# A change to a kernel

A Trainium2 kernel in raw Bass. Each change is traced through the code before it is run; then its result is given, and at the end why.

## The inputs

From the reference program:

~~~python
kernel_name = 'mk_flamingo_gated_d2_seqx_r4_7173f2'
~~~

The reference program's inputs, by name, type and shape:

~~~text
x: float32 [16, 128, 256]
ctx_1024: float32 [16, 128, 256]
mask_Bx1xS2_bk0: bool [16, 1, 128]
g_xattn: float32 [2]
g_ffn: float32 [2]
L0_ffn_Wg: float32 [256, 8]
L0_ffn_W_in: float32 [8, 256, 1024]
L0_ffn_W_out: float32 [8, 512, 256]
L1_xattn_Wq: float32 [256, 256]
L1_xattn_bq: float32 [256]
L1_xattn_Wk: float32 [256, 256]
L1_xattn_bk: float32 [256]
L1_xattn_Wv: float32 [256, 256]
L1_xattn_bv: float32 [256]
L1_ffn_gate_w: float32 [8, 256]
L1_ffn_w1: float32 [8, 256, 1024]
L1_ffn_w2: float32 [8, 1024, 256]
~~~

## The kernel

This version passes the check below. Parts that the changes do not touch are left out, as marked.

~~~python
import math
from contextlib import ExitStack
import numpy as np
import concourse.bass as bass
from concourse import mybir
ALU = mybir.AluOpType
ACT = mybir.ActivationFunctionType
AX = mybir.AxisListType
F32 = mybir.dt.float32
F32R = mybir.dt.float32r
BF16 = mybir.dt.bfloat16
I32 = mybir.dt.int32
U32 = mybir.dt.uint32
U8 = mybir.dt.uint8
P = 128
NB, S, D = 16, 128, 256
T = NB * S
DC = D // P
E, K = 8, 2
QB = 4
NQ = NB // QB
QN = QB * P
NG = K * NB
# ... lines 24 to 31 left out
NA = max(TILES0, TILES1 + 1)
# ... lines 33 to 71 left out
def build(nc, x, ctxt, mask, g_xattn, g_ffn, wg0, w_in, w_out, wq, bq, wk, bk, wvT, bv, wg1T, w1, w2, cf_d, out):
    with ExitStack() as ctx:
        def sb(name, shape, dt=F32):
            return ctx.enter_context(nc.sbuf_tensor(name, shape, dt))
        def sem(name):
            return ctx.enter_context(nc.semaphore(name))
        xn_rows = [nc.dram_tensor(f"xn_rows{layer}", [T, D], F32) for layer in (0, 1)]
        y_rows = [nc.dram_tensor(f"y_rows{layer}", [K * T + NA * P, D], F32) for layer in (0, 1)]
        cf = sb("cf", [P, CF_W])
        cb = sb("cb", [P, 3 * P], BF16)
        xs = sb("xs", [P, NB, D])
        cx = sb("cx", [P, NB, D])
        gT = sb("gT", [P, DC, T])
        vv = sb("vv", [P, NB, D])
        xn = sb("xn", [P, 2, QB, D])
        xT = sb("xT", [P, DC, QN])
        h1 = flat(xT[:, :, :])
        raw = sb("raw", [P, WIN + WOUT1])
        cx2 = raw[:, 0:2 * QB * D].rearrange("p (n b d) -> p n b d", n=2, b=QB)
# ... lines 91 to 93 left out
        bias_at = flat(cx[:, 0:NB // 2, :])
        xg = sb("xg", [P, 2 * CT, D])
        ys = sb("ys", [P, 2 * CT, D])
        mask8 = sb("mask8", [P, NB * S], U8)
        wqkv = sb("wqkv", [P, 3, DC, D])
        bqk = sb("bqk", [P, 2, DC])
        bvb = sb("bvb", [P, D])
        wg = sb("wg", [P, 2, DC, E])
# ... lines 102 to 111 stand in the diff
        top = sb("top", [P, NB, 8])
        topi = sb("topi", [P, NB, 8], U32)
        eidx = sb("eidx", [P, NG])
        oh = sb("oh", [P, E, NG], BF16)
# ... lines 116 to 119 left out
        rr = sb("rr", [P, 4, NB])
# ... lines 121 to 129 left out
        gates = [sb(f"gates{layer}", [P, NG]) for layer in (0, 1)]
# ... lines 131 to 135 left out
        def context_at(name, q):
            at = {"cT": (raw[:, WIN + WOUT0:WIN + WOUT0 + DC * QN], flat(ys[:, QB:2 * QB, :]))[q % 2],
                  "cT again": (raw[:, WIN + WOUT0:WIN + WOUT0 + DC * QN], flat(xT[:, :, :]),
                               flat(xn[:, 1]), flat(xT[:, :, :]))[q]}[name]
# ... lines 140 to 143 left out
        xn0 = [at[:, 0:QB * D].rearrange("p (b d) -> p b d", b=QB) for at in (xflat, ring)]
        prb, pT = (xflat[:, n * QN:(n + 1) * QN].rearrange("p (b s) -> p b s", b=QB) for n in range(2))
# ... lines 146 to 148 left out
        PA, PB, PC, PD = psum("PA"), psum("PB"), psum("PC"), psum("PD")
        def c(name):
            return cf[:, CF[name][0]:CF[name][1]]
        ident, decay = c("ident"), c("decay")
        before, ones_b, iota_b = (cb[:, a:b] for a, b in (CB["before"], CB["ones"], CB["iota"]))
        def tiles_of(pair):
            return range(2 * pair, min(2 * pair + 2, CT))
        def bank0(pair):
            return PB[:, pair % 2, 0:len(tiles_of(pair)) * D].rearrange("p (t c n) -> p t c n", c=DC, n=P)
        def pair_at(x, pair):
            at = tiles_of(pair)
            return x[:, :, at[0] * P:(at[-1] + 1) * P].rearrange("p c (t n) -> p t c n", n=P)
# ... lines 161 to 171 stand in the diff
        zero_ready, zero_out = sem("zero_ready"), sem("zero_out")
        sq_ready, ret_done, ret_used = sem("sq_ready"), sem("ret_done"), sem("ret_used")
        evac_ready, evac_done = sem("evac_ready"), sem("evac_done")
        v_ready = sem("v_ready")
        var_ready, sd_ready = sem("var_ready"), sem("sd_ready")
        coef_ready, xn0_ready, wide_ready, pad_ready = (sem(n) for n in (
            "coef_ready", "xn0_ready", "wide_ready", "pad_ready"))
        xn_ready, lg_done, tanh_ready = sem("xn_ready"), sem("lg_done"), sem("tanh_ready")
        xn_out0 = [sem("xn_out0a"), sem("xn_out0b")]
        xn_out1 = sem("xn_out1")
        chain = sem("dve_chain")
        e_arg, e_ready = sem("e_arg"), sem("e_ready")
        oh_ready, rank_done, map_ready, map_done = (sem(n) for n in ("oh_ready", "rank_done", "map_ready", "map_done"))
        oha_ready, part_ready, group_ready = sem("oha_ready"), sem("part_ready"), sem("group_ready")
        rows_ready = sem("rows_ready")
        win_in, wout_in = [[sem(f"{n}{layer}") for layer in (0, 1)] for n in ("win_in", "wout_in")]
        win_hi, win_lo, wout_hi, wout_lo = [[sem(f"{n}{layer}") for layer in (0, 1)] for n in (
            "win_hi", "win_lo", "wout_hi", "wout_lo")]
        g0_in = [sem(f"g0_in{s}") for s in range(2 * CT)]
        s0_out = [sem(f"s0_out{s}") for s in range(2 * CT)]
# ... lines 192 to 199 stand in the diff
        tab_ready, rows1_back = sem("tab_ready"), sem("rows1_back")
        g1_in = [sem(f"g1_in{p}") for p in range(2)]
        s1_out = [sem(f"s1_out{p}") for p in range(2)]
        xt1_done, xt1_hi, xt1_lo, hid1_done, silu_done = (sem(n) for n in (
            "xt1_done", "xt1_hi", "xt1_lo", "hid1_done", "silu_done"))
        ht1_done, ht1_hi, ht1_lo, y1_done, y1_evac, ys1_free = (sem(n) for n in (
            "ht1_done", "ht1_hi", "ht1_lo", "y1_done", "y1_evac", "ys1_free"))
        fin_ready, fin_out = sem("fin_ready"), sem("fin_out")
        EV1 = {}
        for t in range(NQ + 2):
            for n, q in (("cT", t), ("w", t), ("xT", t - 2), ("gT", t)):
                if 0 <= q < NQ and (n != "w" or t == 0):
                    EV1[n, q] = len(EV1) + 1
        for q in range(NQ):
            for n in ("cT again", "v", "bias"):
# ... lines 215 to 221 stand in the diff
        for t in range(NQ + 2):
            for order, norms in ((VAR, ((0, t), (1, t - 1))), (COEF, ((1, t - 2), (0, t))), (XN, ((1, t - 2),))):
                for n, q in norms:
# ... lines 225 to 231 stand in the diff
        def tiles(dram, row0, n):
            return dram[row0:row0 + n * P, :].rearrange("(b p) d -> p b d", p=P)
        TAB_EXPERT, TAB_SPLIT, TAB_LANDED, TAB_NUMBER = range(4)
        w_in_v = w_in.rearrange("e (c p) f -> e p c f", p=P)
# ... lines 236 to 247 left out
        def _(sp):
            for q in range(NQ):
                sp.dma_start(xs[:, q * QB:(q + 1) * QB, :],
                             x[q * QB:(q + 1) * QB].rearrange("b p d -> p b d")).then_inc(x_in[q], 16)
                if q == 0:
                    sp.dma_start(cf[:, :], cf_d).then_inc(cf_in, 16)
                sp.dma_start(cx[:, q * QB:(q + 1) * QB, :],
                             ctxt[q * QB:(q + 1) * QB].rearrange("b p d -> p b d")).then_inc(ctx_in[q], 16)
                if q == 0:
                    sp.dma_start(gts[:, 0:2], g_xattn.partition_broadcast(P)).then_inc(g_in, 16)
                    sp.dma_start(gts[:, 2:4], g_ffn.partition_broadcast(P)).then_inc(g_in, 16)
                    for n, w in enumerate((wq, wk, wvT)):
                        sp.dma_start(wqkv[:, n, :, :], w.rearrange("(c p) d -> p c d", p=P)).then_inc(small_in, 16)
                    for n, b in enumerate((bq, bk)):
                        sp.dma_start(bqk[:, n, :], b).then_inc(small_in, 16)
                    sp.dma_start(bvb[:, :], bv.partition_broadcast(P)).then_inc(small_in, 16)
                    for n, w in enumerate((wg0, wg1T)):
                        sp.dma_start(wg[:, n, :, :], w.rearrange("(c p) e -> p c e", p=P)).then_inc(small_in, 16)
            sp.dma_start(mask8[:, :], mask.rearrange("b o s -> (b o s)").partition_broadcast(P)).then_inc(mask_in, 16)
            def load(layer, wanted, first):
                src, n = ((w_in_v, w_out_v), (w1_v, w2_v))[layer][1 - first], (DC, (FB0, FB1)[layer])[1 - first]
                dst = raw[:, 0:WIN] if first else raw[:, WIN:WIN + (WOUT0, WOUT1)[layer]]
                sp.dma_start(dst.rearrange("p (c f) -> p c f", c=n), src[wanted])\
                    .then_inc((win_in if first else wout_in)[layer], 16)
            load(0, 0, False)
            sp.wait_ge(zero_ready, 1)
            for n in range(K * NQ):
                sp.dma_start(tiles(y_rows[0], n * QN, QB), ys[:, 0:QB, :]).then_inc(zero_out, 16)
            for q in range(NQ):
                sp.wait_ge(xn_ready, XN[1, q])
                sp.dma_start(tiles(xn_rows[0], q * QN, QB), xn[:, q % 2]).then_inc(xn_out0[q % 2], 16)
            sp.wait_ge(ret_done, NQ)
            load(0, 0, True)
            for e in range(1, E):
                for hi, lo, first in ((win_hi[0], win_lo[0], True), (wout_hi[0], wout_lo[0], False)):
                    parts = DC if first else 1
                    sp.wait_ge(hi, parts * e)
                    sp.wait_ge(lo, parts * e)
# ... lines 286 to 292 stand in the diff
                load(1, 0, first)
            for s in range(2 * CT):
                sp.wait_ge(s0_out[s], 16 * E // 2)
            for t in range(NQ + 3):
                if t < NQ:
                    if t >= 2:
# ... lines 299 to 305 stand in the diff
                changes = sp.value_load(tabi[0:1, TAB_LANDED, bass.ds(j, 1)], min_val=0, max_val=16 * (E + 1))
                with sp.If(changes > 0):
                    e = sp.value_load(tabi[0:1, TAB_EXPERT, bass.ds(j, 1)], min_val=0, max_val=E - 1)
                    need = sp.value_load(tabi[0:1, TAB_SPLIT, bass.ds(j, 1)], min_val=1,
                                         max_val=PIECES * (TILES1 + 1))
                    for hi, lo, first in ((win_hi[1], win_lo[1], True), (wout_hi[1], wout_lo[1], False)):
                        sp.wait_ge(hi, need)
                        sp.wait_ge(lo, need)
# ... lines 314 to 321 stand in the diff
                sp.dma_start(out[q * QB:(q + 1) * QB].rearrange("b p d -> p b d"),
                             xs[:, q * QB:(q + 1) * QB, :]).then_inc(fin_out, 16)
            sp.wait_ge(fin_out, 16 * NQ)
        @block.gpsimd
        def _(pool):
            pool.memset(ys[:, 0:QB, :], 0.0).then_inc(zero_ready, 1)
            for t in range(NQ):
# ... lines 329 to 331 left out
                pool.tensor_tensor(cx2[:, t % 2], cx[:, t * QB:(t + 1) * QB, :], cx[:, t * QB:(t + 1) * QB, :],
                                   ALU.mult).then_inc(sq_ready, 1)
                if t == 0:
                    pool.wait_ge(cf_in, 16)
                    pool.wait_ge(small_in, 16 * 8)
                    for n, wide in enumerate((bq_wide, bk_wide)):
                        for k in range(DC):
                            ins = pool.tensor_tensor(wide[:, k, :], c("ones"),
                                                     bqk[:, n, k:k + 1].broadcast_to([P, P]), ALU.mult)
                    ins.then_inc(wide_ready, 1)
# ... lines 342 to 346 left out
            def scatter0(e):
                for t in range(CT):
                    s = (e % 2) * CT + t
                    pool.wait_ge(y0_evac, 2 + e * CT + t + 1)
                    pool.indirect_dma_start(y_rows[0].ap(), bass.IndirectOffsetOnAxis(
                        ap=row_y[:, e * CT + t:e * CT + t + 1], axis=0), ys[:, s, :], None).then_inc(s0_out[s], 16)
                    if e >= 1:
                        pool.wait_ge(s0_out[s - CT if s >= CT else s + CT], 16 * ((e + 1) // 2))
                        pool.sem_inc(ys0_free, 1)
            def group_part(layer):
                pool.wait_ge(oha_ready, layer + 1)
                pool.tensor_tensor(rhs_a[:, :, NA:2 * NA], oha[:, :, :],
                                   c("group1").unsqueeze(2).broadcast_to([P, NG, NA]), ALU.mult)\
                    .then_inc(group_ready, 1)
            def value_bias(q):
                pool.wait_ge(evac_done, EV1["v", q])
                v = vv[:, q * QB:(q + 1) * QB, :]
                pool.tensor_tensor(v, v, bvb[:, :].unsqueeze(1).broadcast_to([P, QB, D]), ALU.add)\
                    .then_inc(v_ready, 1)
# ... lines 366 to 369 left out
            pool.wait_ge(zero_out, 16 * K * NQ)
            gather0(0)
            gather0(1)
            for q in range(2):
                value_bias(q)
            for e in range(E):
                if e + 2 < E:
# ... lines 377 to 384 stand in the diff
                    ap=row_x[:, j:j + 1], axis=0)).then_inc(g1_in[j % 2], 16)
            pool.wait_ge(rows_ready, 2)
            pool.wait_ge(xn_out1, 16 * NQ)
            gather1(0)
            gather1(1)
            def scatter1(j):
                pool.wait_ge(y1_evac, 2 + j + 1)
                pool.indirect_dma_start(y_rows[1].ap(), bass.IndirectOffsetOnAxis(ap=row_y[:, j:j + 1], axis=0),
                                        ys[:, j % 2, :], None).then_inc(s1_out[j % 2], 16)
            def free1(j):
                pool.wait_ge(s1_out[j % 2], 16 * (j // 2 + 1))
                pool.sem_inc(ys1_free, 1)
# ... lines 397 to 408 left out
            needed = number(pool)
            for j in range(FULL1, TILES1):
                with pool.If(needed > j):
                    ahead1(j)
# ... lines 413 to 418 stand in the diff
            act.activation(tg[:, :], gts[:, :], ACT.Tanh).then_inc(tanh_ready, 1)
# ... lines 420 to 426 stand in the diff
                    ins = act.activation(dst[:, b, :], xs[:, q * QB + b, :], ACT.Identity,
                                         scale=rstd[:, n, b:b + 1], bias=nmr[:, n, b:b + 1])
                ins.then_inc(xn_ready if n else xn0_ready, 1)
            def keys_out(q):
                act.wait_ge(evac_ready, EV1["gT", q])
                for k in range(DC):
                    ins = act.activation(gT[:, k, q * QN:(q + 1) * QN], PC[:, k, :], ACT.Identity,
                                         bias=gbias[:, k:k + 1])
                ins.then_inc(evac_done, 1)
            def context_out(n, q):
                act.wait_ge(evac_ready, EV1[n, q])
                act.activation(context_at(n, q), PB[:, :, :], ACT.Copy).then_inc(evac_done, 1)
            for t in range(NQ + 2):
                if t < NQ:
                    root(0, t)
                if t >= 2:
# ... lines 443 to 445 left out
                    normalise(1, q, xn[:, q % 2])
# ... lines 447 to 450 left out
                if t == 0:
                    normalise(0, 0, xn0[0])
                    act.wait_ge(evac_ready, EV1["w", 0])
                    act.activation(wkqT, PC[:, :, 0:D], ACT.Copy)
                    act.activation(u_wide, PD[:, 1, 0:DC * P].rearrange("p (c n) -> p c n", c=DC), ACT.Copy)
                    act.activation(c("causal"), PD[:, 1, DC * P:DC * P + P], ACT.Copy)
# ... lines 457 to 460 left out
                if t >= 2:
                    act.wait_ge(evac_ready, EV1["xT", t - 2])
                    act.activation(xT[:, :, :], PB[:, :, :], ACT.Copy).then_inc(evac_done, 1)
# ... lines 464 to 467 left out
            def values_out(q):
# ... lines 469 to 471 left out
                act.wait_ge(evac_ready, EV1["bias", q])
                act.activation(bias_at[:, q * QN:(q + 1) * QN], PA[:, q % 2, :], ACT.Copy).then_inc(evac_done, 1)
            def part_part(layer):
                act.wait_ge(oha_ready, layer + 1)
                act.activation(rhs_a[:, :, 0:NA], oha[:, :, :], ACT.Copy, scale=c("part")).then_inc(part_ready, 1)
# ... lines 477 to 484 left out
            def wout0(e):
                act.wait_ge(wout_in[0], e * 16 + 16)
                act.activation(whi[:, WIN:WIN + WOUT0], raw[:, WIN:WIN + WOUT0], ACT.Copy).then_inc(wout_hi[0], 1)
            def xt0(e, pair):
                act.wait_ge(xt0_done, e * PAIRS + pair + 1)
                act.activation(pair_at(xhi, pair), bank0(pair), ACT.Copy).then_inc(xt0_hi, 1)
            def hid0(e, first=False):
                for s in range(STEPS0 + 1):
# ... lines 493 to 497 left out
                    if s >= 1:
                        act.wait_ge(hid0_used, e * STEPS0 + s + 2)
                        act.activation(hid_at(hhi, s - 1), ga[:, (s - 1) % 4, :], ACT.Copy).then_inc(h0_hi, 1)
# ... lines 501 to 518 left out
            act.sem_inc(y0_evac, 2)
# ... lines 520 to 533 left out
            def split1(arrived, count, done, pieces):
                act.wait_ge(arrived, count)
                for n in range(PIECES):
                    act.activation(whi[:, pieces(n)], raw[:, pieces(n)], ACT.Copy).then_inc(done, 1)
            context_out("cT again", 2)
            split1(win_in[1], 16, win_hi[1], piece_in)
            values_out(2)
            context_out("cT again", 3)
# ... lines 542 to 556 stand in the diff
                    if q >= 2:
                        act.wait_ge(pv_used, q - 1)
                    for b in range(QB):
                        ins = act.activation(prb[:, b, :], PA[:, 0, b * S:(b + 1) * S], ACT.Exp,
# ... lines 561 to 577 stand in the diff
            def landed(j):
                return act.value_load(tabi[0:1, TAB_LANDED, bass.ds(j, 1)], min_val=0, max_val=16 * (E + 1))
            def win1(j, count):
                with act.If(count > 0):
# ... lines 582 to 591 left out
            def xt1(par, j):
                act.wait_ge(xt1_done, j + 1)
                act.activation(xhi[:, par, 0:D], PB[:, par, 0:D], ACT.Copy).then_inc(xt1_hi, 1)
# ... lines 595 to 598 left out
            def turn1(j):
                for n in range(2):
                    act.wait_ge(ht1_done, j * 2 + n + 1)
                    act.activation(hhi[:, n * 512:(n + 1) * 512], PC[:, n, :], ACT.Copy).then_inc(ht1_hi, 1)
# ... lines 603 to 612 left out
            act.sem_inc(silu_done, 2)
# ... lines 614 to 627 left out
        def _(dve):
            links = [0]
            def link(ins):
                links[0] += 1
                ins.then_inc(chain, 1)
                dve.wait_ge(chain, links[0])
            def norm_stats(n, q):
                for b in range(QB):
# ... lines 636 to 648 stand in the diff
                    dve.wait_ge(x_in[t], 16)
                    norm_stats(0, t)
                if t >= 2:
                    coefs(1, t - 2)
                if t == 0:
                    coefs(0, 0)
                if 0 <= t - 1 < NQ:
# ... lines 656 to 660 left out
                    rows = flat(xn0[q % 2])
                    link(dve.scalar_tensor_tensor(rows, rows, tg[:, 0:1], flat(PA[:, :, :]), ALU.mult, ALU.mult))
                    dve.sem_inc(ret_used, 1)
                    if t < NQ:
                        coefs(0, t)
                    xq = flat(xs[:, q * QB:(q + 1) * QB, :])
                    link(dve.tensor_tensor(xq, xq, rows, ALU.add))
                    norm_stats(1, q)
            link(dve.tensor_copy(cb[:, :], cf[:, CF["before"][0]:CF["iota"][1]]))
            dve.sem_inc(cb_ready, 1)
            def best_two(src):
                for b in range(NB):
                    ins = dve.max(top[:, b, :], src[:, b, :])
                link(ins)
                for b in range(NB):
                    ins = dve.max_index(topi[:, b, :], top[:, b, :], src[:, b, :])
                link(ins)
                link(dve.tensor_copy(eidx[:, :].rearrange("p (k b) -> p k b", k=K),
# ... lines 679 to 681 left out
                dve.sem_inc(oh_ready, 1)
            def ranks(layer):
                dve.wait_ge(rank_done, layer + 1)
# ... lines 685 to 691 left out
            def invert(layer, slot):
# ... lines 693 to 699 left out
                dve.sem_inc(oha_ready, 1)
                for g in range(NG):
                    ins = dve.tensor_scalar(ohb[:, g, :], iota_b, sm[:, 6, g:g + 1], None, ALU.is_equal)
                link(ins)
                dve.sem_inc(map_ready, 1)
                dve.wait_ge(map_done, layer + 1)
# ... lines 706 to 712 left out
                link(dve.tensor_scalar(row_x[:, :], row_y[:, :], T - 1, None, ALU.bitwise_and))
                dve.sem_inc(rows_ready, 1)
            def over_e(ap):
                return ap.unsqueeze(2).broadcast_to([P, NB, E])
            dve.wait_ge(lg_done, 1)
            logits = PD[:, 0, 0:NB * E].rearrange("p (b e) -> p b e", e=E)
            link(dve.tensor_reduce(rr[:, 0, :], logits, AX.X, ALU.max))
            link(dve.tensor_tensor(lg[:, :, :], logits, over_e(rr[:, 0, :]), ALU.subtract))
            dve.sem_inc(e_arg, 1)
            dve.wait_ge(e_ready, 1)
            link(dve.tensor_reduce(rr[:, 2, :], pr[:, :, :], AX.X, ALU.add))
            link(dve.reciprocal(rr[:, 3, :], rr[:, 2, :]))
            link(dve.tensor_tensor(pr[:, :, :], pr[:, :, :], over_e(rr[:, 3, :]), ALU.mult))
# ... lines 726 to 728 left out
            link(dve.tensor_scalar(sm[:, 1, :], sm[:, 0, :], float(CAP), float(64 * P), ALU.is_ge, ALU.mult))
            link(dve.tensor_tensor(sm[:, 2, :], sm[:, 1, :], sm[:, 0, :], ALU.add))
            link(dve.scalar_tensor_tensor(sm[:, 3, :], eidx[:, :], float(CAP), sm[:, 2, :], ALU.mult, ALU.add))
            dve.wait_ge(zero_out, 16 * K * NQ)
            invert(0, sm[:, 3, :])
            link(dve.tensor_scalar(sm[:, 4, :], sm[:, 0, :], float(CAP), None, ALU.is_lt))
            link(dve.tensor_tensor(sm[:, 5, :].rearrange("p (k b) -> p k b", k=K),
                                   top[:, :, 0:K].rearrange("p b k -> p k b"),
                                   sm[:, 4, :].rearrange("p (k b) -> p k b", k=K), ALU.mult))
            link(dve.tensor_tensor(rr[:, 0, :], sm[:, 5, 0:NB], sm[:, 5, NB:NG], ALU.add))
            link(dve.tensor_scalar(rr[:, 2, :], rr[:, 0, :], 1e-9, None, ALU.max))
            link(dve.reciprocal(rr[:, 3, :], rr[:, 2, :]))
            link(dve.tensor_scalar(rr[:, 3, :], rr[:, 3, :], tg[:, 2:3], None, ALU.mult))
            for k in range(K):
# ... lines 743 to 748 stand in the diff
                dve.scalar_tensor_tensor(at, mask8[:, q * QN:(q + 1) * QN], NEG, at, ALU.mult, ALU.add)\
                    .then_inc(pad_ready, 1)
            dve.wait_ge(mask_in, 16)
            for q in range(2):
                pad(q)
            def win0(e, k):
                dve.wait_ge(win_hi[0], e * DC + k + 1)
                at = slice(k * 2 * F0, (k + 1) * 2 * F0)
                dve.tensor_tensor(wlo[:, at], raw[:, at], whi[:, at].bitcast(F32), ALU.subtract)\
                    .then_inc(win_lo[0], 1)
            def wout0(e):
                dve.wait_ge(wout_hi[0], e + 1)
                at = slice(WIN, WIN + WOUT0)
                dve.tensor_tensor(wlo[:, at], raw[:, at], whi[:, at].bitcast(F32), ALU.subtract)\
                    .then_inc(wout_lo[0], 1)
            def xt0(e, pair):
                dve.wait_ge(xt0_hi, e * PAIRS + pair + 1)
                dve.tensor_tensor(pair_at(xlo, pair), bank0(pair), pair_at(xhi, pair).bitcast(F32), ALU.subtract)\
                    .then_inc(xt0_lo, 1)
            def hid0(e, first=False):
                for s in range(STEPS0 + 1):
                    if s < STEPS0:
                        dve.wait_ge(gelu_done, e * STEPS0 + s + 1)
                        dve.tensor_tensor(ga[:, s % 4, :], ga[:, s % 4, :], (PA, PC)[s % 2][:, 1, 0:HALF],
                                          ALU.mult).then_inc(hid0_used, 1)
                    if s >= 1:
                        dve.wait_ge(h0_hi, e * STEPS0 + s)
                        dve.tensor_tensor(hid_at(hlo, s - 1), ga[:, (s - 1) % 4, :],
                                          hid_at(hhi, s - 1).bitcast(F32), ALU.subtract).then_inc(h0_lo, 1)
# ... lines 778 to 785 left out
            dve.sem_inc(hid0_used, 2)
            dve.sem_inc(h0_lo, 4)
            dve.sem_inc(ys0_free, 2 * CT)
# ... lines 789 to 799 left out
            def low(dst, src, hi):
                return dve.tensor_tensor(dst, src, hi.bitcast(F32), ALU.subtract)
            def split1(before_it, hi_done, done, pieces):
                for n in range(PIECES):
# ... lines 804 to 829 stand in the diff
                    link(dve.tensor_reduce(att[:, q % 2, 0, :], PA[:, 0, :].rearrange("p (b s) -> p b s", b=QB), AX.X,
                                           ALU.max))
# ... lines 832 to 838 stand in the diff
                    link(dve.reciprocal(att[:, q % 2, 3, :], att[:, q % 2, 2, :]))
                    link(dve.tensor_scalar(att[:, q % 2, 3, :], att[:, q % 2, 3, :], tg[:, 1:2], None, ALU.mult))
                    dve.wait_ge(pv_done, q + 1)
                    for b in range(QB):
                        xb = xs[:, q * QB + b, :]
                        ins = dve.scalar_tensor_tensor(xb, PC[:, b // 2, (b % 2) * D:(b % 2 + 1) * D],
# ... lines 845 to 851 stand in the diff
            ranks(1)
            link(dve.tensor_scalar(tei[:, 0, :], incl[:, :, NG - 1], float(P - 1), None, ALU.add))
            link(dve.tensor_scalar(tei[:, 1, :], tei[:, 0, :], 7, None, ALU.arith_shift_right))
            link(dve.tensor_copy(te[:, 0, :], tei[:, 1, :]))
            link(dve.tensor_tensor_scan(te[:, 1, :], c("ones")[:, 0:E], te[:, 0, :], 0.0, ALU.mult, ALU.add))
            link(dve.tensor_tensor(te[:, 2, :], te[:, 1, :], te[:, 0, :], ALU.subtract))
            link(dve.tensor_scalar(te[:, 3, :], te[:, 2, :], float(P), None, ALU.mult))
            link(dve.tensor_tensor(loc[:, :, :], loc[:, :, :], te[:, 3, :].unsqueeze(2).broadcast_to([P, E, NG]),
                                   ALU.add))
            pick(sm[:, 0, :])
            invert(1, sm[:, 0, :])
            over_a = c("iota_a").unsqueeze(2).broadcast_to([P, NA, E])
            ends, starts = (te[:, n, :].unsqueeze(1).broadcast_to([P, NA, E]) for n in (1, 2))
            link(dve.tensor_tensor(tab, over_a, ends, ALU.is_ge))
            link(dve.tensor_reduce(tabf[:, 0, :], tab, AX.X, ALU.add))
            link(dve.tensor_scalar(tabi[:, TAB_EXPERT, :], tabf[:, 0, :], float(E - 1), None, ALU.min))
            link(dve.tensor_tensor(tab, over_a, starts, ALU.is_ge))
            link(dve.tensor_tensor(tab, tab, starts, ALU.mult))
# ... lines 870 to 873 left out
            link(dve.tensor_scalar(tabf[:, 3, 1:NA], tabf[:, 1, 0:NA - 1], 2.0, None, ALU.add))
            link(dve.tensor_scalar(tabi[:, TAB_SPLIT, :], tabf[:, 3, :], float(PIECES), None, ALU.mult))
            link(dve.tensor_tensor_scan(tabf[:, 4, :], c("ones")[:, 0:NA], tabf[:, 2, :], 1.0, ALU.mult, ALU.add))
            link(dve.scalar_tensor_tensor(tabi[:, TAB_LANDED, :], tabf[:, 4, :], 16.0, tabf[:, 2, :], ALU.mult,
                                          ALU.mult))
            link(dve.tensor_copy(tabi[:, TAB_NUMBER, 0:1], te[:, 1, E - 1:E]))
            dve.sem_inc(tab_ready, 1)
            link(dve.tensor_tensor(rr[:, 0, :], top[:, :, 1], top[:, :, 0], ALU.subtract))
            dve.sem_inc(e_arg, 1)
            dve.wait_ge(e_ready, 2)
            link(dve.tensor_scalar(rr[:, 2, :], rr[:, 1, :], 1.0, None, ALU.add))
# ... lines 885 to 890 stand in the diff
                with dve.If(new > 0):
                    split1(j * PIECES + PIECES, win_hi[1], win_lo[1], piece_in)
                with dve.Else():
                    dve.drain().then_inc(win_lo[1], PIECES)
# ... lines 895 to 899 left out
            def xt1(par, j):
                dve.wait_ge(xt1_hi, j + 1)
                low(xlo[:, par, 0:D], PB[:, par, 0:D], xhi[:, par, 0:D]).then_inc(xt1_lo, 1)
            def evac1(par, j):
                dve.wait_ge(y1_done, j + 2)
                dve.wait_ge(ys1_free, j + 1)
                dve.tensor_copy(ys[:, par, :], PD[:, par, 0:D]).then_inc(y1_evac, 1)
# ... lines 907 to 920 left out
            dve.sem_inc(xt1_lo, 2)
            dve.sem_inc(ht1_lo, 2)
            dve.sem_inc(y1_evac, 2)
            dve.sem_inc(ys1_free, 2)
# ... lines 925 to 938 left out
            for q in range(NQ):
                combine(1, q)
                dve.sem_inc(fin_ready, 1)
        @block.tensor
        def _(pe):
            def turn(src):
                for k in range(DC):
                    for b in range(QB):
                        mm = pe.transpose(PB[:, k, b * P:(b + 1) * P], src[:, b, k * P:(k + 1) * P], ident)
                return mm
# ... lines 949 to 952 left out
            def router(layer, q):
                for b in range(QB):
                    mm = product(PD[:, 0, (q * QB + b) * E:(q * QB + b + 1) * E],
                                 [xT[:, k, b * P:(b + 1) * P] for k in range(DC)],
                                 [wg[:, layer, k, :] for k in range(DC)])
                if q == NQ - 1:
                    mm.then_inc(lg_done, 1)
# ... lines 960 to 982 left out
            def context(n, q):
                pe.wait_ge(ctx_in[q], 16)
                if n == "cT" and q >= 1:
                    pe.wait_ge(evac_done, EV1["xT", q - 3] if q >= 3 else EV1["cT", q - 1])
                elif n == "cT again":
                    pe.wait_ge(evac_done, EV1[n, q] - 1)
                turn(cx[:, q * QB:(q + 1) * QB, :]).then_inc(evac_ready, 1)
            def keys(q):
                pe.wait_ge(evac_done, max(EV1["cT", q], EV1["w", 0], EV1.get(("gT", q - 1), 0)))
# ... lines 992 to 996 left out
            def values(q):
# ... lines 998 to 1006 left out
                product(PA[:, q % 2, :], [u_wide[:, k, :] for k in range(DC)] + [ident],
                        [cT[:, k, :] for k in range(DC)] +
                        [c("causal").unsqueeze(1).broadcast_to([P, QB, S])]).then_inc(evac_ready, 1)
            for t in range(NQ + 2):
# ... lines 1011 to 1015 left out
                if t >= 2:
                    q = t - 2
                    pe.wait_ge(xn_ready, XN[1, q])
                    if t < NQ:
                        pe.wait_ge(evac_done, EV1["cT", t])
                    else:
                        pe.wait_ge(evac_done, EV1["xT", q - 1])
                    turn(xn[:, q % 2]).then_inc(evac_ready, 1)
                if t < NQ:
                    keys(t)
                if t >= 2:
                    pe.wait_ge(evac_done, EV1["xT", t - 2])
                    router(0, t - 2)
            def ranks(layer):
                pe.wait_ge(oh_ready, layer + 1)
# ... lines 1031 to 1033 left out
            def invert(layer):
                for ready in (map_ready, part_ready, group_ready):
                    pe.wait_ge(ready, layer + 1)
# ... lines 1037 to 1076 left out
            def out0(par, e, tiles_now):
                for t in tiles_now:
# ... lines 1079 to 1082 left out
                    exact(PD[:, (par * CT + t) % 2, 0:D],
                          *([h[:, f * CAP + t * P:f * CAP + (t + 1) * P] for f in range(FB0)] for h in (hhi, hlo)),
                          *([w[:, WIN + f * D:WIN + (f + 1) * D] for f in range(FB0)] for w in (whi, wlo)))\
# ... lines 1086 to 1094 left out
            pe.wait_ge(evac_done, EV1["bias", 1])
# ... lines 1096 to 1101 left out
            hid0(E // 2 - 1, 1, E - 1)
            out0(1, E - 1, range(CT))
            pe.wait_ge(hid0_used, E * STEPS0 + 2)
            for q in range(2, NQ):
# ... lines 1106 to 1130 stand in the diff
                    pe.wait_ge(evac2_done, EV2["pT", q])
                    if q >= 1:
                        pe.wait_ge(pv_used, q)
                    pe.wait_ge(v_ready, q + 1)
                    for b in range(QB):
                        mm = pe.matmul(PC[:, b // 2, (b % 2) * D:(b % 2 + 1) * D], pT[:, b, :], vv[:, q * QB + b, :],
                                       start=True, stop=True)
                    mm.then_inc(pv_done, 1)
                if t < NQ:
                    pe.wait_ge(evac2_done, EV2["xT2", t])
                    pe.wait_ge(pad_ready, t + 1)
                    if t >= 1:
                        pe.wait_ge(exp_done, t)
                    for b in range(QB):
                        n = (t * QB + b) * S
                        mm = product(PA[:, 0, b * S:(b + 1) * S],
# ... lines 1147 to 1152 stand in the diff
                pe.wait_ge(g1_in[par], i * 16 + 16)
                pe.wait_ge(xt1_lo, j + 1)
                for k in range(DC):
                    mm = pe.transpose(PB[:, par, k * P:(k + 1) * P], xg[:, par, k * P:(k + 1) * P], ident)
# ... lines 1157 to 1173 left out
            def out1(par, j):
# ... lines 1175 to 1177 left out
                for n in range(PIECES):
                    pe.wait_ge(wout_lo[1], (j + 1) * PIECES + n + 1)
                    mm = exact(PD[:, par, 0:D], *([h[:, f * P:(f + 1) * P] for f in range(n * per, (n + 1) * per)]
                                                  for h in (hhi, hlo)),
                               *([w[:, WIN + f * D:WIN + (f + 1) * D] for f in range(n * per, (n + 1) * per)]
                                 for w in (whi, wlo)), first=n == 0, last=n == PIECES - 1)
                mm.then_inc(y1_done, 1)
            pe.sem_inc(y1_done, 1)
            pe.sem_inc(hid1_done, 1)
# ... lines 1187 to 1232 left out
~~~

## The check

Each version is built for the chip and then run in the instruction-level simulator with its race detector on. The run must end, and the outputs must be finite and agree with the reference within bounds. A version can fail by a data race, a semaphore race, a deadlock, NaN or inf, wrong values, a read of memory that it has not written, or a refusal by the build. The simulator fills memory that was never written with NaN and refuses most reads of bytes that still belong to an earlier tile.

## Change 1, to the kernel above

~~~diff
--- before.py
+++ after.py
@@ -102,10 +102,10 @@
         gts = sb("gts", [P, 4])
         tg = sb("tg", [P, 4])
         stats = sb("stats", [P, QB, 6])
-        mv = sb("mv", [P, 4, QB, 2])
-        sd = sb("sd", [P, 4, QB])
-        rstd = sb("rstd", [P, 4, QB])
-        nmr = sb("nmr", [P, 4, QB])
+        mv = sb("mv", [P, 5, QB, 2])
+        sd = sb("sd", [P, 5, QB])
+        rstd = sb("rstd", [P, 5, QB])
+        nmr = sb("nmr", [P, 5, QB])
         gbias = sb("gbias", [P, DC])
         lg = sb("lg", [P, NB, E])
         pr = sb("pr", [P, NB, E])
@@ -161,11 +161,14 @@
         def hid_at(h, s):
             half, fb = divmod(s, FB0)
             return h[:, fb * CAP + half * HALF:fb * CAP + (half + 1) * HALF]
+        def place(n, q):
+            return n + (q % 2 if n == 3 else 0)
         def yk(layer, q, k):
             if layer == 0:
                 return ((ys[:, 0:QB, :], ys[:, QB:2 * QB, :]),
                         (xg[:, 2 * CT - QB:2 * CT, :], ring[:, 0:QB * D].rearrange("p (b d) -> p b d", b=QB)))[q % 2][k]
-            return cx[:, (2 * (q % 2) + k) * QB:(2 * (q % 2) + k + 1) * QB, :]
+            rows = cx[:, :, :] if q < 2 else gT[:, :, :].rearrange("p c (b d) -> p (c b) d", d=D)
+            return rows[:, (2 * (q % 2) + k) * QB:(2 * (q % 2) + k + 1) * QB, :]
         cf_in, cb_ready, g_in, small_in, mask_in = (sem(n) for n in ("cf_in", "cb_ready", "g_in", "small_in", "mask_in"))
         x_in = [sem(f"x_in{q}") for q in range(NQ)]
         ctx_in = [sem(f"ctx_in{q}") for q in range(NQ)]
@@ -192,8 +195,9 @@
         xt0_done, xt0_hi, xt0_lo, hid0_done, gelu_done, hid0_used, h0_hi, h0_lo = (sem(n) for n in (
             "xt0_done", "xt0_hi", "xt0_lo", "hid0_done", "gelu_done", "hid0_used", "h0_hi", "h0_lo"))
         y0_done, y0_evac, ys0_free = sem("y0_done"), sem("y0_evac"), sem("ys0_free")
-        y_in = [sem(f"y_in{q}") for q in range(2)]
-        yk_used = sem("yk_used")
+        y_in = [sem(f"y_in{q}") for q in range(NQ)]
+        yk_used, gates_ready, share_done, pool_chain, xn3_ready = (sem(n) for n in (
+            "yk_used", "gates_ready", "share_done", "pool_chain", "xn3_ready"))
         evac2_ready, evac2_done = sem("evac2_ready"), sem("evac2_done")
         sc_done, sc_ready, exp_done, pv_done, pv_used = (sem(n) for n in (
             "sc_done", "sc_ready", "exp_done", "pv_done", "pv_used"))
@@ -215,7 +219,7 @@
                 EV1[n, q] = len(EV1) + 1
         EV2 = {}
         for t in range(NQ + 3):
-            for n, q in (("xT3", t - 3), ("pT", t - 1), ("xT2", t)):
+            for n, q in (("pT", t - 1), ("xT2", t), ("xT3", t - 3)):
                 if 0 <= q < NQ:
                     EV2[n, q] = len(EV2) + 1
         VAR, COEF, XN = {}, {}, {}
@@ -225,7 +229,7 @@
                     if 0 <= q < NQ:
                         order[n, q] = len(order) + 1
         for t in range(NQ + 3):
-            for order, norms in ((VAR, ((2, t), (3, t - 2))), (COEF, ((3, t - 3), (2, t))), (XN, ((3, t - 3), (2, t)))):
+            for order, norms in ((VAR, ((2, t), (3, t - 2))), (COEF, ((3, t - 3), (2, t))), (XN, ((2, t),))):
                 for n, q in norms:
                     if 0 <= q < NQ:
                         order[n, q] = len(order) + 1
@@ -286,7 +290,7 @@
                     load(0, e, first)
             def fetch(layer, q):
                 for k in range(K):
-                    sp.dma_start(yk(layer, q, k), tiles(y_rows[layer], k * T + q * QN, QB)).then_inc(y_in[q % 2], 16)
+                    sp.dma_start(yk(layer, q, k), tiles(y_rows[layer], k * T + q * QN, QB)).then_inc(y_in[q], 16)
             for hi, lo, first in ((win_hi[0], win_lo[0], True), (wout_hi[0], wout_lo[0], False)):
                 sp.wait_ge(hi, (DC if first else 1) * E)
                 sp.wait_ge(lo, (DC if first else 1) * E)
@@ -299,7 +303,7 @@
                         sp.wait_ge(yk_used, t - 1)
                     fetch(0, t)
                 if t >= 3:
-                    sp.wait_ge(xn_ready, XN[3, t - 3])
+                    sp.wait_ge(xn3_ready, t - 2)
                     sp.dma_start(tiles(xn_rows[1], (t - 3) * QN, QB), xn[:, 1]).then_inc(xn_out1, 16)
             sp.wait_ge(tab_ready, 1)
             with sp.Fori(0, TILES1) as j:
@@ -314,8 +318,6 @@
                         load(1, e, first)
             sp.wait_ge(rows1_back, 1)
             for q in range(NQ):
-                if q >= 2:
-                    sp.wait_ge(yk_used, NQ + q - 1)
                 fetch(1, q)
             for q in range(NQ):
                 sp.wait_ge(fin_ready, q + 1)
@@ -377,8 +379,34 @@
                     pool.wait_ge(xt0_done, (e + 1) * PAIRS)
                     gather0(e + 2)
                 scatter0(e)
-            for q in range(2, NQ):
-                value_bias(q)
+            def share(layer, q):
+                pool.wait_ge(y_in[q], 32 * (layer + 1))
+                n = q * QB + QB - 1
+                rows = [yk(layer, q, k)[:, QB - 1, :] for k in range(K)]
+                for k in range(K):
+                    ins = pool.tensor_tensor(rows[k], rows[k], gates[layer][:, k * NB + n:k * NB + n + 1]
+                                             .broadcast_to([P, D]), ALU.mult)
+                for k in range(K):
+                    ins.then_inc(pool_chain, 1)
+                    pool.wait_ge(pool_chain, (layer * NQ + q) * K + k + 1)
+                    ins = pool.tensor_tensor(xs[:, n, :], xs[:, n, :], rows[k], ALU.add)
+                ins.then_inc(share_done, 1)
+            pool.wait_ge(gates_ready, 1)
+            for t in range(NQ + 3):
+                if t < NQ:
+                    share(0, t)
+                if t + 2 in range(2, NQ):
+                    value_bias(t + 2)
+                if t >= 3:
+                    q = t - 3
+                    pool.wait_ge(coef_ready, COEF[3, q])
+                    if q >= 1:
+                        pool.wait_ge(xn_out1, 16 * q)
+                        pool.wait_ge(evac2_ready, EV2["xT3", q - 1])
+                    for b in range(QB):
+                        ins = pool.tensor_scalar(xn[:, 1, b, :], xs[:, q * QB + b, :], mv[:, place(3, q), b, 0:1],
+                                                 rstd[:, place(3, q), b:b + 1], ALU.subtract, ALU.mult)
+                    ins.then_inc(xn3_ready, 1)
             group_part(1)
             def gather1(j):
                 pool.indirect_dma_start(xg[:, j % 2, :], None, xn_rows[1].ap(), bass.IndirectOffsetOnAxis(
@@ -413,6 +441,9 @@
                     scatter1(j)
                     free1(j)
             pool.sem_inc(rows1_back, 1)
+            pool.wait_ge(gates_ready, 2)
+            for q in range(NQ):
+                share(1, q)
         @block.scalar
         def _(act):
             act.wait_ge(g_in, 32)
@@ -420,7 +451,8 @@
             act.wait_ge(cf_in, 16)
             def root(n, q):
                 act.wait_ge(var_ready, VAR[n, q])
-                act.activation(sd[:, n, :], mv[:, n, :, 1], ACT.Sqrt, bias=c("eps")).then_inc(sd_ready, 1)
+                m = place(n, q)
+                act.activation(sd[:, m, :], mv[:, m, :, 1], ACT.Sqrt, bias=c("eps")).then_inc(sd_ready, 1)
             def normalise(n, q, dst):
                 act.wait_ge(coef_ready, COEF[n, q])
                 for b in range(QB):
@@ -542,15 +574,6 @@
             split1(wout_in[1], 16, wout_hi[1], piece_out)
             values_out(3)
             for t in range(NQ + 3):
-                if t >= 3:
-                    if t >= 4:
-                        act.wait_ge(xn_out1, 16 * (t - 3))
-                    normalise(3, t - 3, xn[:, 1])
-                if t < NQ:
-                    root(2, t)
-                if t >= 3:
-                    act.wait_ge(evac2_ready, EV2["xT3", t - 3])
-                    act.activation(xT[:, :, :], PB[:, :, :], ACT.Copy).then_inc(evac2_done, 1)
                 if 0 <= t - 1 < NQ:
                     q = t - 1
                     act.wait_ge(sc_ready, q + 1)
@@ -561,17 +584,19 @@
                                              bias=att[:, q % 2, 1, b:b + 1], scale=SCALE,
                                              accum_out=att[:, q % 2, 2, b:b + 1])
                     ins.then_inc(exp_done, 1)
+                if t >= 3:
+                    root(3, t - 3)
                 if t < NQ:
+                    root(2, t)
                     normalise(2, t, xn[:, 0])
                 if 0 <= t - 1 < NQ:
                     act.wait_ge(evac2_ready, EV2["pT", t - 1])
                     act.activation(pT[:, :, :], PA[:, 1, :].rearrange("p (b s) -> p b s", b=QB), ACT.Copy)\
                         .then_inc(evac2_done, 1)
-                if t < NQ:
-                    act.wait_ge(evac2_ready, EV2["xT2", t])
-                    act.activation(xT[:, :, :], PB[:, :, :], ACT.Copy).then_inc(evac2_done, 1)
-                if 0 <= t - 2 < NQ:
-                    root(3, t - 2)
+                for n, q in (("xT2", t), ("xT3", t - 3)):
+                    if 0 <= q < NQ:
+                        act.wait_ge(evac2_ready, EV2[n, q])
+                        act.activation(xT[:, :, :], PB[:, :, :], ACT.Copy).then_inc(evac2_done, 1)
             part_part(1)
             act.wait_ge(e_arg, 2)
             act.activation(rr[:, 1, :], rr[:, 0, :], ACT.Exp).then_inc(e_ready, 1)
@@ -636,13 +661,14 @@
                     ins = dve.bn_stats(stats[:, b, :], xs[:, q * QB + b, :])
                 link(ins)
                 for b in range(QB):
-                    ins = dve.bn_aggr(mv[:, n, b, :], stats[:, b, :])
+                    ins = dve.bn_aggr(mv[:, place(n, q), b, :], stats[:, b, :])
                 link(ins)
                 dve.sem_inc(var_ready, 1)
             def coefs(n, q):
                 dve.wait_ge(sd_ready, VAR[n, q])
-                link(dve.reciprocal(rstd[:, n, :], sd[:, n, :]))
-                link(dve.scalar_tensor_tensor(nmr[:, n, :], mv[:, n, :, 0], -1.0, rstd[:, n, :], ALU.mult, ALU.mult))
+                m = place(n, q)
+                link(dve.reciprocal(rstd[:, m, :], sd[:, m, :]))
+                link(dve.scalar_tensor_tensor(nmr[:, m, :], mv[:, m, :, 0], -1.0, rstd[:, m, :], ALU.mult, ALU.mult))
                 dve.sem_inc(coef_ready, 1)
             for t in range(NQ + 2):
                 if t < NQ:
@@ -743,6 +769,7 @@
                 ins = dve.tensor_tensor(gates[0][:, k * NB:(k + 1) * NB], sm[:, 5, k * NB:(k + 1) * NB], rr[:, 3, :],
                                         ALU.mult)
             link(ins)
+            dve.sem_inc(gates_ready, 1)
             def pad(q):
                 dve.wait_ge(evac_done, EV1["bias", q])
                 at = bias_at[:, q * QN:(q + 1) * QN]
@@ -804,26 +831,21 @@
                     dve.wait_ge(hi_done, before_it + n + 1)
                     low(wlo[:, pieces(n)], raw[:, pieces(n)], whi[:, pieces(n)]).then_inc(done, 1)
             def combine(layer, q):
-                dve.wait_ge(y_in[q % 2], 32 * (2 * layer + q // 2 + 1))
+                dve.wait_ge(y_in[q], 32 * (layer + 1))
                 for k in range(K):
-                    for b in range(QB):
+                    for b in range(QB - 1):
                         n = q * QB + b
                         ins = dve.scalar_tensor_tensor(xs[:, n, :], yk(layer, q, k)[:, b, :],
                                                        gates[layer][:, k * NB + n:k * NB + n + 1], xs[:, n, :],
                                                        ALU.mult, ALU.add)
                     link(ins)
-                dve.sem_inc(yk_used, 1)
+                dve.wait_ge(share_done, layer * NQ + q + 1)
             split1(0, win_hi[1], win_lo[1], piece_in)
             split1(0, wout_hi[1], wout_lo[1], piece_out)
             for t in range(NQ + 3):
                 if t < NQ:
                     combine(0, t)
-                if t >= 3:
-                    coefs(3, t - 3)
-                if t < NQ:
-                    norm_stats(2, t)
-                if t + 1 in (2, 3):
-                    pad(t + 1)
+                    dve.sem_inc(yk_used, 1)
                 if 0 <= t - 1 < NQ:
                     q = t - 1
                     dve.wait_ge(sc_done, q + 1)
@@ -832,7 +854,7 @@
                     link(dve.tensor_scalar(att[:, q % 2, 1, :], att[:, q % 2, 0, :], -SCALE, None, ALU.mult))
                     dve.sem_inc(sc_ready, 1)
                 if t < NQ:
-                    coefs(2, t)
+                    norm_stats(2, t)
                 if 0 <= t - 2 < NQ:
                     q = t - 2
                     dve.wait_ge(exp_done, q + 1)
@@ -845,7 +867,16 @@
                                                        att[:, q % 2, 3, b:b + 1], xb, ALU.mult, ALU.add)
                     link(ins)
                     dve.sem_inc(pv_used, 1)
-                    norm_stats(3, q)
+                if t >= 3:
+                    coefs(3, t - 3)
+                if t < NQ:
+                    coefs(2, t)
+                if 0 <= t - 2 < NQ:
+                    if t >= 4:
+                        dve.wait_ge(xn3_ready, t - 3)
+                    norm_stats(3, t - 2)
+                if t + 2 in (2, 3):
+                    pad(t + 2)
             dve.wait_ge(lg_done, 2)
             link(dve.tensor_copy(lg[:, :, :], logits))
             best_two(lg)
@@ -885,6 +916,7 @@
             link(dve.reciprocal(rr[:, 3, :], rr[:, 2, :]))
             link(dve.tensor_scalar(gates[1][:, 0:NB], rr[:, 3, :], tg[:, 3:4], None, ALU.mult))
             link(dve.tensor_tensor(gates[1][:, NB:NG], gates[1][:, 0:NB], rr[:, 1, :], ALU.mult))
+            dve.sem_inc(gates_ready, 1)
             def landed(j):
                 return dve.value_load(tabi[0:1, TAB_LANDED, bass.ds(j, 1)], min_val=0, max_val=16 * (E + 1))
             def win1(j, new):
@@ -1106,25 +1138,20 @@
                 context("cT again", q)
                 values(q)
             pe.wait_ge(evac_done, EV1["bias", 3])
-            for t in range(NQ + 3):
-                if t >= 3:
-                    q = t - 3
-                    pe.wait_ge(xn_ready, XN[3, q])
-                    pe.wait_ge(evac2_done, EV2["xT3", q] - 1)
-                    turn(xn[:, 1]).then_inc(evac2_ready, 1)
-                    pe.wait_ge(evac2_done, EV2["xT3", q])
-                    router(1, q)
+            for t in range(NQ + 4):
                 if 0 <= t - 1 < NQ:
                     q = t - 1
                     pe.wait_ge(exp_done, q + 1)
-                    pe.wait_ge(evac2_done, EV2["pT", q] - 1)
+                    if q >= 1:
+                        pe.wait_ge(evac2_done, EV2["pT", q - 1])
                     for b in range(QB):
                         mm = pe.transpose(PA[:, 1, b * S:(b + 1) * S], prb[:, b, :], ident)
                     mm.then_inc(evac2_ready, 1)
+                if t >= 4:
+                    pe.wait_ge(evac2_done, EV2["xT3", t - 4])
+                    router(1, t - 4)
                 if t < NQ:
                     pe.wait_ge(xn_ready, XN[2, t])
-                    if EV2["xT2", t] > 1:
-                        pe.wait_ge(evac2_done, EV2["xT2", t] - (2 if t >= 1 else 1))
                     turn(xn[:, 0]).then_inc(evac2_ready, 1)
                 if 0 <= t - 1 < NQ:
                     q = t - 1
@@ -1147,6 +1174,9 @@
                                      [xT[:, k, b * P:(b + 1) * P] for k in range(DC)] + [ident],
                                      [gT[:, k, n:n + S] for k in range(DC)] + [bias_at[:, n:n + S]])
                     mm.then_inc(sc_done, 1)
+                if 0 <= t - 3 < NQ:
+                    pe.wait_ge(xn3_ready, t - 2)
+                    turn(xn[:, 1]).then_inc(evac2_ready, 1)
             ranks(1)
             invert(1)
             def xt1(i, par, j):
~~~

### Trace

1. The diff in order.
- `mv`, `sd`, `rstd`, `nmr` grow from 4 to 5 planes, and `place(n, q)` sends norm 3 to plane 3 or 4.
- Layer-1 `yk` uses `cx` for q<2 and a view of `gT` for q>=2.
- `y_in` becomes one semaphore per quarter. `gates_ready`, `share_done`, `pool_chain`, `xn3_ready` are new.
- EV2 order becomes pT, xT2, xT3. XN loses norm 3.
- SP waits `xn3_ready`, and the layer-1 fetch loses its `yk_used` wait.
- Pool gets `share` (row QB-1 of each combine) and norm 3 into `xn[:, 1]`; `value_bias` 2 and 3 move into its loop.
- ACT loses norm 3 and reorders roots and evacuations.
- DVE combines three rows of four, then waits `share_done`; its loop is reordered.
- PE's loop is reordered, with the router one trip later (range NQ+4), and some waits go.

2. Space and shapes. The four tensors themselves grow by 32 + 3·16 = 80 bytes per partition, so the sum is skipped. `gT` holds 2·2048 floats; with d=256 the view `"p c (b d) -> p (c b) d"` has 16 rows, with c's stride equal to 8 rows, so it merges. The largest index is (2·1+1)·4+4 = 16, which fits.

3. Do the counted tables match issue order? With NQ=4, VAR's sequence is 2_0, 2_1, 2_2, 3_0, 2_3, 3_1, 3_2, 3_3. DVE issues `norm_stats(2, t)` then `norm_stats(3, t - 2)`: the same sequence. `sd_ready` is counted with VAR too. ACT gives 2_0, 2_1, 2_2, then at t=3 `root(3, 0)`, `root(2, 3)`, then 3_1, 3_2, 3_3: equal. COEF has 3 before 2 in each trip; DVE runs `coefs(3, t - 3)` and then `coefs(2, t)`. XN for norm 2 continues as 5 to 8, and ACT alone raises `xn_ready`, since Pool uses `xn3_ready`.

4. EV2: PE's increments per trip are the prb transposes, the xT2 turn, then the xT3 turn. ACT evacuates pT, then `("xT2", t), ("xT3", t - 3)`. Both follow the table, and each semaphore has one incrementing engine.

5. Do the removed PE waits leave PB exposed? At t=0 the `EV1["bias", 3]` wait follows the last context evacuation. At t=1..3 the xT2 turn overwrites xT2(t-1), whose evacuation `scores(t-1)` awaited. At t=3 the xT3(0) turn follows scores(3), which waited `EV2["xT2", 3]`. At t=4 the router first waits `EV2["xT3", 0]`, then xT3(1) is turned. Trips 5 and 6 do the same, and t=7 only runs router(3). No PB write meets an ACT read, so no collision.

6. Is xT overwritten while PE reads it? ACT writes xT only after the matching turn, and that turn stands behind the scores or router readers in PE's stream. The Trainium skill (TensorE: Matmul & The Clock Gate) states that matmuls start and complete in program order, so the turn's increment covers those reads. Router(0) at t=4 still finds xT3(0), since ACT's next write awaits the xT3(1) turn.

7. PA and probabilities. For q=0 the pT wait is dropped; PA bank 1 last held bias 3, already waited. For q>=1 `EV2["pT", q - 1]` stands. `prb` is rewritten by exp(q) only after ACT passed `evac2_ready` for pT(q-1). `pT` is rewritten only after the next prb turn, which follows pv(q-1) on PE. Scores wait `exp_done`. PC waits `pv_used`.

8. Pool's `share`. Row n = q·4+3 belongs to Pool; DVE's loop is `range(QB - 1)`, so xs and yk rows are disjoint. The multiplies are in place; the second carries `pool_chain`, and its wait target is (layer·4+q)·2+1. The first add carries the next increment, target +2. Each share adds exactly two, so layer 1 starts at 8. The first multiply has no increment of its own: is its result visible? The Trainium skill says GpSimd's queue is strict FIFO and each core owns its partitions; both multiplies run on the same partitions, the first ahead of the awaited one. `gates_ready` covers the gates; `norm_stats(2, t)` reads row 3 after `share_done`.

9. Buffer reuse for layer 0. Fetch 2 waits `yk_used` 1 and fetch 3 waits 2. DVE raises it after both its linked adds and `share_done`, so both readers are finished. `y_in[q]` reaches 32 only from two full DMAs, then 64 in layer 1, long after the 32 waits passed.

10. Norm 3 on Pool. `tensor_scalar` takes two fp32 `[P, 1]` operands from SBUF, writes SBUF, and computes (x - mean)·rstd, the same value. `xn[:, 1]` is rewritten after `xn_out1` 16·q (only q DMAs can have been issued then) and after `EV2["xT3", q - 1]`. For q=0, the old "cT again" 2 readers precede the COEF chain through PE.

11. Planes: `norm_stats(3, 2)` at t=4 rewrites plane 3, read by Pool for q=0; the wait is `xn3_ready` >= 1, exactly q=0. At t=5 it is 2, for q=1. `rstd` is written later still. For norm 2, `bn_aggr` rewrites plane 2 after coefs(2, t-1) awaited the root, and rstd is rewritten after root(2, t), which queues behind normalise(2, t-1) on ACT.

12. Is there a cycle? Trip 3: Pool `share(0, 3)` needs fetch 3, which needs `yk_used` 2, from trip 1. DVE combines, reduces scores(2), raises `sc_ready` 3. ACT exp(2) needs `pv_used` 1, from DVE trip 2. DVE pv(1) needs PE trip 2, done after ACT's pT(1). Then root(3, 0), root(2, 3), both coefs. Pool xn3(0) follows COEF 3_0, PE turns xn[:, 0], pv(2), scores(3), then xT3(0). Trip 4: DVE's `xn3_ready` 1 is already reachable; Pool xn3(1) needs SP's DMA and the xT3(0) turn. Trip 6 drains without new fetches. `v_ready` 3 and 4 come at Pool trips 0 and 1; `pad(2)` and `pad(3)` at DVE trips 0 and 1, ahead of scores 2 and 3. No cycle shows.

13. Layer 1: is `gT` free when fetched early? Fetches follow `rows1_back`, after Pool's scatters; those depend on `xn_out1` of all quarters, hence norm 3 of quarter 3, hence pv(3), which follows all scores on PE. Four quarters now have distinct places, so dropping the `yk_used` wait loses no protection. Lines that define other views are left out and are not guessed at. `fin_ready` follows `share_done`, so the output DMA sees row 3.

14. Weighing: every reordered count agrees with its table and every reused buffer has a wait. The riskiest new access is Pool's write to `xn[:, 1]`, read by both SP's DMA and PE; `pool.wait_ge(evac2_ready, EV2["xT3", q - 1])` with the `xn_out1` wait closes it. The forecast is a pass, with residual doubt in the unprinted lines.

Verdict before the run: it passes the check (chance of passing: 84 in 100).

### Result

The version passed the check.

## Why change 1 passed

A near version failed with a data race:

~~~text
RaceCondition: Single-core race (core 0)
WRITE(mv) without proper synchronization with prior op READ(mv) which is Pool instruction #116, but this WRITE is only synchronized with Pool instructions through #115.
Prior Instruction I-670 :  PL TensorScalarPtr wait:S[coef_ready]>=12 out=[dt.float32@xn_set+1024:[[2048, 128], [1, 256]]] in=[dt.float32@xs_set:[[4096, 128], [1, 256]], dt.float32@mv_set+24:[[32, 128], [1, 1]], dt.float32@rstd_set+12:[[16, 128], [1, 1]]] op0=AluOpType.subtract reverse0=False op1=AluOpType.mult reverse1=False apply_transpose=False is_tensor_scalar_addr=False is_scalar_tensor_tensor=False is_tensor_tensor_scan=False negate_second_output=False 
[cut]
~~~

From that version to this one:

~~~diff
--- before.py
+++ after.py
@@ -103,8 +103,8 @@
         tg = sb("tg", [P, 4])
         stats = sb("stats", [P, QB, 6])
-        mv = sb("mv", [P, 4, QB, 2])
-        sd = sb("sd", [P, 4, QB])
-        rstd = sb("rstd", [P, 4, QB])
-        nmr = sb("nmr", [P, 4, QB])
+        mv = sb("mv", [P, 5, QB, 2])
+        sd = sb("sd", [P, 5, QB])
+        rstd = sb("rstd", [P, 5, QB])
+        nmr = sb("nmr", [P, 5, QB])
         gbias = sb("gbias", [P, DC])
         lg = sb("lg", [P, NB, E])
@@ -162,4 +162,6 @@
             half, fb = divmod(s, FB0)
             return h[:, fb * CAP + half * HALF:fb * CAP + (half + 1) * HALF]
+        def place(n, q):
+            return n + (q % 2 if n == 3 else 0)
         def yk(layer, q, k):
             if layer == 0:
@@ -403,6 +405,6 @@
                         pool.wait_ge(evac2_ready, EV2["xT3", q - 1])
                     for b in range(QB):
-                        ins = pool.tensor_scalar(xn[:, 1, b, :], xs[:, q * QB + b, :], mv[:, 3, b, 0:1],
-                                                 rstd[:, 3, b:b + 1], ALU.subtract, ALU.mult)
+                        ins = pool.tensor_scalar(xn[:, 1, b, :], xs[:, q * QB + b, :], mv[:, place(3, q), b, 0:1],
+                                                 rstd[:, place(3, q), b:b + 1], ALU.subtract, ALU.mult)
                     ins.then_inc(xn3_ready, 1)
             group_part(1)
@@ -450,5 +452,6 @@
             def root(n, q):
                 act.wait_ge(var_ready, VAR[n, q])
-                act.activation(sd[:, n, :], mv[:, n, :, 1], ACT.Sqrt, bias=c("eps")).then_inc(sd_ready, 1)
+                m = place(n, q)
+                act.activation(sd[:, m, :], mv[:, m, :, 1], ACT.Sqrt, bias=c("eps")).then_inc(sd_ready, 1)
             def normalise(n, q, dst):
                 act.wait_ge(coef_ready, COEF[n, q])
@@ -659,11 +662,12 @@
                 link(ins)
                 for b in range(QB):
-                    ins = dve.bn_aggr(mv[:, n, b, :], stats[:, b, :])
+                    ins = dve.bn_aggr(mv[:, place(n, q), b, :], stats[:, b, :])
                 link(ins)
                 dve.sem_inc(var_ready, 1)
             def coefs(n, q):
                 dve.wait_ge(sd_ready, VAR[n, q])
-                link(dve.reciprocal(rstd[:, n, :], sd[:, n, :]))
-                link(dve.scalar_tensor_tensor(nmr[:, n, :], mv[:, n, :, 0], -1.0, rstd[:, n, :], ALU.mult, ALU.mult))
+                m = place(n, q)
+                link(dve.reciprocal(rstd[:, m, :], sd[:, m, :]))
+                link(dve.scalar_tensor_tensor(nmr[:, m, :], mv[:, m, :, 0], -1.0, rstd[:, m, :], ALU.mult, ALU.mult))
                 dve.sem_inc(coef_ready, 1)
             for t in range(NQ + 2):
@@ -869,4 +873,6 @@
                     coefs(2, t)
                 if 0 <= t - 2 < NQ:
+                    if t >= 4:
+                        dve.wait_ge(xn3_ready, t - 3)
                     norm_stats(3, t - 2)
                 if t + 2 in (2, 3):
~~~

Pool's norm 3 reads its mean straight from `mv`, which the old ACT `normalise` did not: of the statistics, that read only `rstd` and `nmr`. Their rewrite in `coefs(3, q+1)` waited on `sd_ready` from a root queued behind `normalise(3, q)` on ACT.

The near version's message names the Pool read: `coef_ready` >= 12 is COEF[3, 0] (8 layer-0 entries, then 2_0, 2_1, 2_2, 3_0), and `mv_set+24` is plane 3, b=0. The writer is cut off; likely it is the `bn_aggr` of `norm_stats(3, 1)`, which DVE issues in trip 3 soon after `coefs(3, 0)`, with no wait for that Pool read.

`place(3, q)` sends quarter 1 to plane 4. In trip 4 `norm_stats(3, 2)` returns to plane 3 behind `dve.wait_ge(xn3_ready, t - 3)` = 1, met by Pool's quarter 0; trip 5 waits for 2, quarter 1, before plane 4 is rewritten. `rstd` is rewritten a trip later still, in `coefs(3, 2)` and `coefs(3, 3)`.

The deciding rule, that a write needs an ordering behind an earlier read on another engine, comes from the message; the skill's architecture page says engines synchronize only through semaphores. The chip was not run.

The trace in hindsight. The forecast was right. 

Step 11 decided it: it pairs each return to a plane with its wait, "exactly q=0" at trip 4 and 2 for q=1 at trip 5; both recount correctly. It did not spell out that quarter 1 no longer follows quarter 0 into one plane, which is what the near version ran into. Step 14 named `xn[:, 1]` as the riskiest access; the near version failed on `mv`.

For step 13, the pass shows that no race was detected there in the simulator and settles nothing about the chip.

To carry over. When a per-tile computation moves to another engine, list every operand it reads there, small statistics included, and for each find the wait that holds back the next writer of the same slot, checking which tile its count stands for.
